# A change to a kernel

A Trainium2 kernel in raw Bass. Each change is traced through the code before it is run; then its result is given, and at the end why.

## The inputs

From the reference program:

~~~python
kernel_name = 'mk_macaron_d1_jaxref_r8_b83ca2'
~~~

The reference program's inputs, by name, type and shape:

~~~text
L0_attn_x: float32 [2, 1024, 256]
L0_attn_wq: float32 [256, 16, 128]
L0_attn_wk: float32 [256, 16, 128]
L0_attn_wv: float32 [256, 16, 128]
L0_attn_wo: float32 [16, 128, 256]
L0_ffn_gate_w: float32 [8, 256]
L0_ffn_w_up: float32 [704, 256]
L0_ffn_w_gate: float32 [704, 256]
L0_ffn_w_down: float32 [256, 704]
L0_ffn_up_A: float32 [8, 16, 256]
L0_ffn_up_B: float32 [8, 704, 16]
L0_ffn_gate_A: float32 [8, 16, 256]
L0_ffn_gate_B: float32 [8, 704, 16]
L0_ffn_down_A: float32 [8, 16, 704]
L0_ffn_down_B: float32 [8, 256, 16]
~~~

## The kernel

This version passes the check below. Parts that the changes do not touch are left out, as marked.

~~~python
from contextlib import ExitStack
import numpy as np
import concourse.bass as bass
from concourse import mybir
ALU = mybir.AluOpType
ACT = mybir.ActivationFunctionType
AX = mybir.AxisListType
F32 = mybir.dt.float32
F32R = mybir.dt.float32r
BF16 = mybir.dt.bfloat16
U32 = mybir.dt.uint32
I32 = mybir.dt.int32
# ... lines 13 to 20 left out
CHUNKS = TOKENS // CHUNK
CT = CHUNK // P
HEADS, HD = 16, 128
PAIRS = HEADS // 2
EXPERTS, RANK, HIDDEN = 8, 16, 704
ER = EXPERTS * RANK
FULL = HIDDEN // P
TAIL = HIDDEN - FULL * P
HT = FULL + 1
# ... lines 30 to 35 left out
OFF_A = KT * EXPERTS
BLOCK0 = OFF_A + KT * 2 * ER
BLOCK = 1152
AT_UP, AT_GATE, AT_LORA_UP, AT_LORA_GATE, AT_DOWN_A, AT_DOWN = 0, 256, 512, 640, 768, 896
TAIL_LORA_UP, TAIL_LORA_GATE, TAIL_DOWN_A, TAIL_DOWN, TAIL_DOWN_B = 256, 384, 512, 640, 896
FFN_COLS = BLOCK0 + HT * BLOCK
SPLITS = 1 + HT
EARLY_SPLITS = 4
MASK_ROWS = 4 * EXPERTS
ROUTE_CHAIN, ROUTE_MAX, ROUTE_SHIFTED, ROUTE_SUMMED = 12, 6, 7, 8
EX_M1, EX_D, EX_C1, EX_C2 = range(4)
EX_COLS = 4 * P
UM_UP, UM_UP_STEP, UM_GATE, UM_GATE_STEP = range(4)
U, G, S0, S1, D1, D2, OUT0, OUT1 = range(8)
MASK_BANK, SPREAD_BANKS = S0, [S1, S0, S1, S0]
FIRST_MASK_BANK, FIRST_SPREAD_BANKS = D1, [D2, D1, D2, D1]
LN_BANKS = [(U, G), (S0, S1), (D1, D2), (OUT0, OUT1)]
# ... lines 53 to 59 stand in the diff
T_LAG, PV_LAG, OUT_LAG = 2, 5, 8
ROPE_LAG = 2
PAIR_SPLITS_AT = {"o": 7, "v": 17, "k": 21, "q": 23}
DRAIN_STEPS = OUT_LAG + 1
EARLY_NORMS = 3
STATS_AT, STATS_STEP = [-11, -6, 6], [1, 1, 0]
NORM_AT, TURN_AT = [-1, 2, 7], [2, 3, 8]
DRAIN_SPLIT_AT, DRAIN_SPLITS = 3, EARLY_SPLITS
GROUPS_AT = [0, 1, 2, 3, 4, 6, 8, 10]
UNIT_GROUPS = 12
KINDS = ["v", "k", "q", "o"]
RAW_OF = {"k": 0, "q": 1, "v": 2, "o": 2}
def tile_groups(i):
    first = 1 - i % 2
    out = []
    while first <= i + 1 - i % 2:
        n = min(4, i + 2 - i % 2 - first)
# ... lines 77 to 79 left out
def build(nc, x_in, ffn_w, expand_w, attn_w, rope_w, out):
    with ExitStack() as ctx:
# ... lines 82 to 85 left out
        x_sb = sbuf(ctx, "x_sb", [P, TILES, D])
# ... lines 87 to 132 left out
        with ExitStack() as st:
# ... lines 134 to 136 left out
            for k in "kq":
# ... lines 138 to 147 left out
            for i in range(2):
                for kind in (q_h, q_l, k_h, k_l):
                    kind.append(sbuf(st, f"qk{i}_{len(q_h) + len(q_l) + len(k_h) + len(k_l)}", [P, SEQ], F32R))
# ... lines 151 to 211 left out
        dm_parts = sem("dm_parts")
# ... lines 213 to 215 left out
        out_done = sem("out_done")
        x_updated = sem("x_updated")
# ... lines 218 to 252 left out
        def rope_low_part(eng, index, u, k):
            eng.wait_ge(proj_high, index + 1)
            h, l = ((k_h, k_l), (q_h, q_l))[k % 2]
            cols = slice(512 * (k // 2), 512 * (k // 2) + 512)
            low(eng, l[u % 2][:, cols], rot[:, k % 2], h[u % 2][:, cols]).then_inc(proj_ready, 1)
# ... lines 258 to 283 left out
        def tile_at(p, t):
            return (p, t) if t >= 0 else (p - 1, t + STEPS)
# ... lines 286 to 290 left out
        def side_work(p, t, first, last):
            if t >= STEPS:
# ... lines 293 to 306 left out
        def misc_bank(t):
            return MISC_BANKS[t % SEQ_TILES] if t < STEPS else MISC_BANKS[-1]
        def rotation_to_end(p, t, first, last):
            if t < ROPE_LAG:
                work = None if first else side_work(p - 1, t - ROPE_LAG + STEPS, False, False)
# ... lines 312 to 314 left out
        def tile_of_step(p, t, lag, first):
            q, s = tile_at(p, t - lag)
            return None if (first and t < lag) or t - lag >= STEPS else (q, s)
# ... lines 318 to 337 left out
        def _(sp):
# ... lines 339 to 343 left out
            def load(p, kind):
                sp.dma_start(w_raw[RAW_OF[kind]][:], attn_w[p, KINDS.index(kind)]).then_inc(wa_loaded[kind], 16)
            def load_pair(p):
                for kind, last, count in (("k", "k", p), ("q", "q", p), ("v", "o", p), ("o", "v", p + 1)):
                    sp.wait_ge(wa_ready[last], count)
                    sp.nop(nofuse=True)
                    load(p, kind)
# ... lines 351 to 370 left out
            sp.wait_ge(scores_done, STEPS * PAIRS)
            load_expand()
            for c in range(CHUNKS - 1):
                sp.wait_ge(x_updated, 2 * (CHUNKS + c) + 2)
                sp.dma_start(out_view[c], chunk_tiles(c)).then_inc(stored, 16)
            for half in range(2):
                tiles = slice(CT // 2 * half, CT // 2 * half + CT // 2)
                sp.wait_ge(x_updated, 2 * (2 * CHUNKS - 1) + half + 1)
# ... lines 379 to 382 left out
        def _(pool):
# ... lines 384 to 392 left out
            def layer_norm(n, k=0):
                pool.wait_ge(ln_var, n + 1)
                pool.tensor_tensor(rstd[:, k], var_eps[:, k], minus_half[:], ALU.pow).then_inc(ln_rstd, 1)
# ... lines 396 to 415 left out
            def ffn_chunk(f, c):
                g = CHUNKS * f + c
                ahead = c < CHUNKS - 1
                for m in range(FULL):
                    if f == 0 and c > 0 and m == 2:
                        layer_norm(CHUNKS + c - 1)
                    if ahead and m == 4:
# ... lines 423 to 425 left out
                    if ahead and m == 3:
# ... lines 427 to 432 left out
            def ffn(f):
                if f == 0:
                    for c in range(CHUNKS):
                        layer_norm(c, c % 2)
                        if c == CHUNKS - 2:
                            split_ffn(f, 0)
                else:
                    layer_norm(2 * CHUNKS + EARLY_NORMS, EARLY_NORMS % 2)
# ... lines 441 to 450 left out
            def rope_sin(index, ch):
                pool.wait_ge(proj_swapped, index + 1)
                need(pool, proj_rot, index)
                pool.tensor_tensor(rot_sin[:], swapped[:], rope[:, 1, 512 * ch:512 * ch + 512], ALU.mult)\
                    .then_inc(proj_sin, 1)
            def attention(p, first, last):
                for t in range(STEPS + (DRAIN_STEPS if last else 0)):
                    q, s = tile_at(p, t - 1)
                    if s < STEPS and not (first and t == 0):
                        n = P * (s % SEQ_TILES + 1)
                        pool.wait_ge(inv_done, STEPS * q + s + 1)
                        pool.nop(nofuse=True)
                        pool.tensor_scalar(probs[s % 4][:, 0:n], probs[s % 4][:, 0:n], inv_sum[:, s % 4:s % 4 + 1], 1.0,
                                           ALU.mult, ALU.mult).then_inc(probs_ready, 1)
                    side = side_work(p, t, first, last)
                    if side and side[0] == "proj":
                        rope_sin(side[2], side[3] // 2)
                    turn = rotation_to_end(p, t, first, last)
                    if turn:
                        rope_low_part(pool, turn[2], turn[1], turn[3])
                    if last:
                        for c in range(EARLY_NORMS):
                            if t == STEPS + STATS_AT[c] + CT * STATS_STEP[c] + 1:
                                layer_norm(2 * CHUNKS + c, c % 2)
                        if 0 <= t - STEPS - DRAIN_SPLIT_AT - 1 < DRAIN_SPLITS:
# ... lines 476 to 487 stand in the diff
            attention(PAIRS - 1, False, True)
            ffn(1)
        @block.scalar
        def _(act):
            def split_ffn(f, n):
                act.wait_ge(w_loaded[n], 16 * (f + 1))
                at = block_cols(n)
                act.activation(w_h[:, at], w_in[:, at], ACT.Copy).then_inc(w_high, 1)
            def keep_logits(f, c):
                act.wait_ge(logitsT_done, 4 * f + c + 1)
                act.activation(logitsT(c), ps[0:EXPERTS, LOGIT_BANKS[c], :], ACT.Copy).then_inc(logitsT_kept, 1)
            def layer_norm_high(n, c, banks=(OUT0, OUT1)):
                for kt in range(KT):
                    act.wait_ge(xn_turned, KT * n + (kt + 1))
                    act.activation(xnT_h[:, kt, chunk_cols(c)], ps[:, banks[kt], :], ACT.Copy)\
                        .then_inc(xn_high, 1)
            def mask_high_part(g, bank):
# ... lines 505 to 522 left out
            def silu(g, m, j):
                rows, bank = (P, U) if m < FULL else (TAIL, G)
# ... lines 525 to 528 left out
            def hid_high_part(g, m, j):
                rows = P if m < FULL else TAIL
# ... lines 531 to 534 left out
            def mixed_high_part(g, m):
                rows = P if m < FULL else TAIL
# ... lines 537 to 543 left out
            def ffn_chunk(f, c):
                g = CHUNKS * f + c
                ahead = c < CHUNKS - 1
                for m in range(HT):
                    if ahead and m == 4:
# ... lines 549 to 551 left out
                    if ahead and m == 1:
                        mask_high_part(g + 1, MASK_BANK)
                    if ahead and m == 2:
                        keep_spread(g + 1, EX_C1, SPREAD_BANKS)
                    if f == 0 and c > 0 and m == 4:
                        layer_norm_high(CHUNKS + c - 1, c - 1, (S0, S1))
                    if m < FULL:
                        silu(g, m, 1)
                        hid_high_part(g, m, 0)
                    else:
                        if f == 0 and not ahead:
                            split_pair("k", 0)
                        hid_high_part(g, m, 0)
                        if f == 0 and not ahead:
                            split_pair("q", 0)
                            act.wait_ge(mixed_used, stage(g, FULL))
                            swap_halves(0, FIRST_PROJECTIONS[0])
                        silu(g, m, 1)
                    if ahead and m == 1:
                        keep_spread(g + 1, EX_M1, SPREAD_BANKS)
                        keep_spread(g + 1, EX_D, SPREAD_BANKS)
                    if ahead and m == 2:
                        keep_spread(g + 1, EX_C2, SPREAD_BANKS)
                    if ahead and m == 3:
                        um_high_part(g + 1, UM_UP)
                        um_high_part(g + 1, UM_UP_STEP)
                    if c == 0 and EARLY_SPLITS + m < SPLITS:
                        split_ffn(f, EARLY_SPLITS + m)
                    hid_high_part(g, m, 1)
                    if c > 0 and m == 0:
                        dm_high_part(g - 1)
# ... lines 583 to 588 stand in the diff
            def ffn(f):
                if f == 0:
                    for c in range(CHUNKS):
                        layer_norm_high(c, c, LN_BANKS[c])
                        split_ffn(f, c)
                        if c > 0:
                            keep_logits(f, c - 1)
                else:
                    layer_norm_high(2 * CHUNKS + EARLY_NORMS - 1, EARLY_NORMS - 1, LN_BANKS[EARLY_NORMS - 1])
                    act.wait_ge(y_added, 8 * PAIRS)
                    for c in range(EARLY_NORMS):
                        keep_logits(f, c)
                    layer_norm_high(2 * CHUNKS + EARLY_NORMS, EARLY_NORMS, LN_BANKS[EARLY_NORMS])
                keep_logits(f, CHUNKS - 1)
                act.wait_ge(expand_loaded, 16 * (f + 1))
                act.activation(expand[:].rearrange("p a b -> p (a b)"), expand_raw[:], ACT.Copy).then_inc(expand_ready, 1)
                act.wait_ge(route_chain, ROUTE_CHAIN * f + ROUTE_SHIFTED)
# ... lines 606 to 610 left out
            def split_pair(kind, p):
                act.wait_ge(wa_loaded[kind], 16 * (p + 1))
                if kind in "kq":
                    need(act, proj_done, 16 * p - (kind == "k"))
                elif kind == "v":
                    need(act, v_done, 8 * p)
                else:
                    need(act, y_done, 8 * p)
                act.activation(wa_h[kind][:].rearrange("p a b -> p (a b)"), w_raw[RAW_OF[kind]][:], ACT.Copy)\
                    .then_inc(wa_high[kind], 1)
# ... lines 621 to 625 left out
            def rope_high(index, u, k):
                act.wait_ge(proj_rot, index + 1)
                h = (k_h, q_h)[k % 2]
                act.activation(h[u % 2][:, 512 * (k // 2):512 * (k // 2) + 512], rot[:, k % 2], ACT.Copy)\
                    .then_inc(proj_high, 1)
# ... lines 631 to 634 left out
            def attention(p, first, last):
                for t in range(STEPS + (DRAIN_STEPS if last else 0)):
# ... lines 637 to 648 left out
                    if turn:
                        rope_high(turn[2], turn[1], turn[3])
# ... lines 651 to 656 left out
                    side = side_work(p, t, first, last)
                    if side and side[0] == "v":
                        value_high(side[2], side[1], side[3], misc_bank(t))
                    if t < STEPS:
                        view, a, n = score_view(t % 2, t % SEQ_TILES)
                        act.wait_ge(max_done, STEPS * p + t + 1)
# ... lines 663 to 665 left out
                                       bias=neg_max[:, t % 4:t % 4 + 1], scale=-1.0,
                                       accum_out=row_sum[:, t % 4:t % 4 + 1]).then_inc(exp_done, 1)
                    if first and t < 2:
                        rope_high(2 + t, 0, 2 + t)
                    if first and t == 0:
                        layer_norm_high(2 * CHUNKS - 1, CHUNKS - 1)
                    if side and side[0] == "proj":
                        swap_halves(side[2], misc_bank(t))
                    for kind, at in PAIR_SPLITS_AT.items():
                        if t == at and (kind == "o" or not last):
                            split_pair(kind, p + (kind != "o"))
                    if last:
                        for c in range(EARLY_NORMS):
                            if t == STEPS + TURN_AT[c] + 1:
                                layer_norm_high(2 * CHUNKS + c, c, LN_BANKS[c])
                        if 0 <= t - STEPS - DRAIN_SPLIT_AT < DRAIN_SPLITS:
                            if t == STEPS + DRAIN_SPLIT_AT:
# ... lines 683 to 689 stand in the diff
            split_pair("v", 0)
            swap_halves(3, FIRST_PROJECTIONS[3])
            attention(0, True, False)
            for p in range(1, PAIRS - 1):
                attention(p, False, False)
            attention(PAIRS - 1, False, True)
            ffn(1)
        @block.vector
        def _(dve):
            def layer_norm_stats(n, c, k=0):
                for tt in range(CT):
                    tile_stats(c, tt, k, tt == CT - 1)
                aggregate(n, k)
            def tile_stats(c, tt, k, is_last):
                ins = dve.bn_stats(stats[:, k, tt, :], x_sb[:, ds(CT * c + tt, 1), :].rearrange("p a d -> p (a d)"))
                if is_last:
                    ins.then_inc(ln_stats, 1)
            def aggregate(n, k):
                dve.wait_ge(ln_stats, n + 1)
                dve.nop(nofuse=True)
# ... lines 710 to 714 left out
            def layer_norm(n, c, k=0, dst=xn, ahead=0, tiles=range(CT)):
                if tiles[0] == 0:
                    dve.wait_ge(ln_rstd, n + 1)
                    need(dve, xn_turned, KT * (n - ahead))
                for tt in tiles:
                    ins = dve.tensor_scalar(dst[:, tt, :], x_sb[:, ds(CT * c + tt, 1), :].rearrange("p a d -> p (a d)"),
                                            mean_var[:, k, tt, 0:1], rstd[:, k, tt:tt + 1], ALU.subtract, ALU.mult)
                if tiles[-1] == CT - 1:
                    ins.then_inc(xn_ready, 1)
# ... lines 724 to 781 left out
            def update_x(g, c, banks=(0, 1)):
                for k in banks:
                    dve.wait_ge(out_done, 2 * g + (k + 1))
                    tiles = x_sb[:, ds(CT * c + 2 * k, 2), :].rearrange("p a d -> p (a d)")
                    dve.scalar_tensor_tensor(out=tiles, in0=ps[:, OUT0 + k, :], scalar=0.5, in1=tiles,
                                             op0=ALU.mult, op1=ALU.add).then_inc(x_updated, 1)
# ... lines 788 to 793 left out
            def mask_low_rank(g, s):
# ... lines 795 to 797 left out
                dve.tensor_tensor(part_sum[:, s % 2], ps[:, S1 if s < UM_GATE else S0, :], spread[:, g % 2, s % 2],
                                  ALU.mult).then_inc(um_raw, 1)
            def weigh_gate(g, m, j):
# ... lines 801 to 804 left out
                if m < FULL:
                    if m > 0:
                        dve.wait_ge(hid_low, 2 * FULL * g + 2 * m - 1 + j)
                    dve.wait_ge(gate_done, 2 * FULL * g + 2 * m + j + 1)
                    dve.tensor_tensor(hid[:, j], ps[:, G, :], spread[:, g % 2, EX_C1 + j], ALU.mult)\
                        .then_inc(gate_weighed, 1)
                else:
                    dve.wait_ge(hid_low, 2 * FULL * g + 2 * m - 1 + j)
                    dve.wait_ge(up_done, 2 * x + j + 1)
                    dve.tensor_tensor(hid[0:TAIL, j], ps[TAIL:2 * TAIL, G, :], spread[TAIL:2 * TAIL, g % 2, EX_C1 + j],
                                      ALU.mult).then_inc(gate_weighed, 1)
            def hidden(g, m, j):
                rows = P if m < FULL else TAIL
# ... lines 818 to 821 left out
            def mix(g, m):
                rows = P if m < FULL else TAIL
                x = stage(g, m)
                dve.wait_ge(hid_done, 2 * x + 2)
                if m > 0:
                    dve.wait_ge(mixed_low, FULL * g + m)
# ... lines 828 to 830 left out
            def tail_hid_low(g, j):
                dve.wait_ge(hid_high, 2 * stage(g, FULL) + j + 1)
                low(dve, hid_h[TAIL:P, j], hid[0:TAIL, j], hid_h[0:TAIL, j]).then_inc(tail_low, 1)
            def tail_mixed_low(g):
                dve.wait_ge(mixed_high, stage(g, FULL) + 1)
                low(dve, mixed_h[TAIL:P], mixed[0:TAIL], mixed_h[0:TAIL]).then_inc(tail_low, 1)
            def dm_part(g, j):
                dve.wait_ge(hid_used, 2 * stage(g, FULL) + j + 1)
                if j == 0:
                    dve.tensor_tensor(part_sum[:, 0], ps[:, D1, :], spread[:, g % 2, EX_M1], ALU.mult).then_inc(dm_parts, 1)
                else:
                    dve.scalar_tensor_tensor(out=part_sum[:, 1], in0=spread[:, g % 2, EX_D], scalar=0.0, in1=ps[:, D2, :],
                                             op0=ALU.max, op1=ALU.mult).then_inc(dm_parts, 1)
            def dm_sum(g):
                dve.wait_ge(dm_parts, 2 * g + 2)
# ... lines 846 to 854 left out
            def ffn_chunk(f, c):
                g = CHUNKS * f + c
                ahead = c < CHUNKS - 1
                norm = f == 0 and c > 0
                for m in range(HT):
                    if ahead and m == 0:
                        pad_mask(g + 1, c + 1)
                    if norm and m == 2:
                        dve.wait_ge(x_updated, 2 * g)
                        dve.nop(nofuse=True)
                        layer_norm_stats(CHUNKS + c - 1, c - 1)
                    if norm and m == 3:
                        layer_norm(CHUNKS + c - 1, c - 1)
                    if norm and m == 5:
                        layer_norm_low(CHUNKS + c - 1, c - 1, (S0, S1))
                    if ahead and m == 4:
                        mask_low_rank(g + 1, UM_GATE)
                        mask_low_rank(g + 1, UM_GATE_STEP)
                    weigh_gate(g, m, 0)
                    hidden(g, m, 0)
                    if c > 0 and m == 0:
                        dm_part(g - 1, 0)
                    if ahead and m == 1:
                        mask_low_part(g + 1, MASK_BANK)
                    if c > 0 and m == 1:
                        update_x(g - 1, c - 1)
# ... lines 881 to 891 stand in the diff
                    hidden(g, m, 1)
                    if c > 0 and m == 0:
                        dm_part(g - 1, 1)
                        dm_sum(g - 1)
                    mix(g, m)
                    if c > 0 and m == 0:
                        dm_low_part(g - 1)
                    if m == FULL:
                        tail_hid_low(g, 1)
# ... lines 901 to 916 stand in the diff
                    dve.memset(cm_pad[:], 0.0)
                    for c in range(CHUNKS + 1):
                        if c < CHUNKS:
                            dve.wait_ge(x_loaded[c], 16)
                            if c == 0:
                                dve.wait_ge(consts_made, 5)
                            layer_norm_stats(c, c, c % 2)
                        if c > 0:
                            layer_norm(c - 1, c - 1, (c - 1) % 2, xn_of(c - 1, 0), min(c - 1, 1))
                        if c > 1:
                            layer_norm_low(c - 2, c - 2, LN_BANKS[c - 2])
                else:
                    dve.wait_ge(y_added, 8 * PAIRS)
                    dve.nop(nofuse=True)
                    last = 2 * CHUNKS + EARLY_NORMS
                    layer_norm_stats(last, EARLY_NORMS, EARLY_NORMS % 2)
                    dve.memset(cm_pad[:], 0.0)
                    layer_norm_low(last - 1, EARLY_NORMS - 1, LN_BANKS[EARLY_NORMS - 1])
                    layer_norm(last, EARLY_NORMS, EARLY_NORMS % 2, xn_of(EARLY_NORMS, 1), 1)
# ... lines 936 to 940 left out
            def split_pair(kind, p):
                dve.wait_ge(wa_high[kind], p + 1)
                low(dve, wa_l[kind][:].rearrange("p a b -> p (a b)"), w_raw[RAW_OF[kind]][:],
                    wa_h[kind][:].rearrange("p a b -> p (a b)")).then_inc(wa_ready[kind], 1)
            def rope_cos(index, k, bank):
                dve.wait_ge(proj_done, index + 1)
                need(dve, proj_ready, index - 1)
                dve.tensor_tensor(rot[:, k % 2], ps[:, bank, :], rope[:, 0, 512 * (k // 2):512 * (k // 2) + 512],
                                  ALU.mult).then_inc(proj_cos, 1)
            def rope_sum(index, k):
                dve.wait_ge(proj_cos, index + 1)
                dve.wait_ge(proj_sin, index + 1)
                dve.tensor_tensor(rot[:, k % 2], rot[:, k % 2], rot_sin[:], ALU.add).then_inc(proj_rot, 1)
# ... lines 954 to 957 left out
            def invert_sum(p, t, first):
                tile = tile_of_step(p, t, 1, first)
                if tile:
                    q, s = tile
                    dve.wait_ge(exp_done, STEPS * q + s + 1)
                    dve.reciprocal(inv_sum[:, s % 4:s % 4 + 1], row_sum[:, s % 4:s % 4 + 1]).then_inc(inv_done, 1)
            def norm_early(n, c, d):
                k = c % 2
                if d == STATS_AT[c]:
                    dve.wait_ge(y_added, 8 * PAIRS - (6, 4, 2)[c])
                    dve.nop(nofuse=True)
# ... lines 969 to 973 left out
                if d == NORM_AT[c]:
                    if c == 0:
                        dve.wait_ge(proj_ready, UNITS * 4 * PAIRS)
                        dve.wait_ge(scores_done, STEPS * PAIRS - SEQ_TILES)
                    elif c == 1:
                        dve.wait_ge(scores_done, STEPS * PAIRS)
                    layer_norm(n, c, k, xn_of(c, 1), min(c, 1))
                if d == TURN_AT[c] + 1:
                    layer_norm_low(n, c, LN_BANKS[c])
            def attention(p, first, last):
                for t in range(STEPS + (DRAIN_STEPS if last else 0)):
                    y = out_of_step(p, t, OUT_LAG + 1, first)
                    if y:
                        b, c, index, _ = y
                        tiles = x_sb[:, SEQ_TILES * b + 2 * c:SEQ_TILES * b + 2 * c + 2, :].rearrange("p a d -> p (a d)")
                        dve.wait_ge(y_done, index + 1)
                        need(dve, y_added, index - 3)
                        dve.tensor_tensor(tiles, ps[:, misc_bank(t - 1), :], tiles, ALU.add).then_inc(y_added, 1)
                    turn = rotation_to_end(p, t, first, last)
                    if turn:
                        rope_sum(turn[2], turn[3])
                    if t % 2 == 1:
                        invert_sum(p, t, first)
                    if t < STEPS:
                        view, a, n = score_view(t % 2, t % SEQ_TILES)
                        dve.wait_ge(scores_done, STEPS * p + t + 1)
                        dve.nop(nofuse=True)
                        dve.tensor_tensor_reduce(out=view, in0=view,
                                                 in1=causal[:, SEQ - a * n:].rearrange("p (a n) -> p a n", a=a),
                                                 scale=-SCALE, scalar=HUGE, op0=ALU.add, op1=ALU.min,
                                                 accum_out=neg_max[:, t % 4:t % 4 + 1]).then_inc(max_done, 1)
                    if first and t < 2:
                        rope_sum(2 + t, 2 + t)
                        rope_low_part(dve, 2 + t, 0, 2 + t)
                    if first and t == 0:
                        layer_norm_low(2 * CHUNKS - 1, CHUNKS - 1)
                    tile = tile_of_step(p, t, T_LAG + 1, first)
                    if tile:
                        q, s = tile
                        i = s % SEQ_TILES
                        half = P * (i % 2)
                        for n, (slot, count) in enumerate(tile_groups(i)):
                            dve.wait_ge(pT_high, groups_before(q, s) + n + 1)
                            bank = T_BANK + (GROUPS_AT[i] + n) % 2
                            low(dve, pT_l[i // 2 % 2][:, slot:slot + count, half:half + P],
                                ps[:, bank, 0:P * count].rearrange("p (a b) -> p a b", a=count),
                                pT_h[i // 2 % 2][:, slot:slot + count, half:half + P]).then_inc(pT_ready, 1)
                    side = side_work(p, t, first, last)
                    if side and side[0] == "proj":
                        rope_cos(side[2], side[3], misc_bank(t))
                    elif side:
                        value_low(side[2], side[1], side[3], misc_bank(t))
                    chunk = chunk_of_step(p, t, PV_LAG + 1, first)
                    if chunk:
                        u, c, index, _, _ = chunk
                        h, l = ((oA_h[:, 256 * c:256 * c + 256], oA_l[:, 256 * c:256 * c + 256]) if u % 2 == 0
                                else (oB_h[:, c % 2], oB_l[:, c % 2]))
                        dve.wait_ge(o_high, index + 1)
                        low(dve, l, ps[:, PV_BANK, 0:256], h).then_inc(o_ready, 1)
                    if t % 2 == 0:
                        invert_sum(p, t, first)
                    for kind, at in PAIR_SPLITS_AT.items():
                        if t == at + 1 and (kind == "o" or not last):
                            split_pair(kind, p + (kind != "o"))
                    if last:
# ... lines 1039 to 1048 stand in the diff
                attention(p, False, False)
            attention(PAIRS - 1, False, True)
            ffn(1)
        @block.tensor
        def _(pe):
            def product(dst, w, x, start, stop, skip=False):
                pe.matmul(dst, w[0], x[0], start=start, stop=False, skip_group_check=skip)
                pe.matmul(dst, w[0], x[1], start=False, stop=False, skip_group_check=skip)
                return pe.matmul(dst, w[1], x[0], start=False, stop=stop, skip_group_check=skip)
            def xnT(kt, cols):
                return xnT_h[:, kt, cols], xnT_l[:, kt, cols]
            def layer_norm(n, src=xn, banks=(OUT0, OUT1)):
                pe.wait_ge(xn_ready, n + 1)
                for kt in range(KT):
                    if banks == (OUT0, OUT1):
                        need(pe, xnT_ready, KT * n - (KT - 1) + kt)
                    for tt in range(CT):
                        ins = pe.transpose(ps[:, banks[kt], P * tt:P * tt + P], src[:, tt, P * kt:P * kt + P], ident[:])
                    ins.then_inc(xn_turned, 1)
# ... lines 1068 to 1086 left out
            def bank_free(bank):
                if bank in bank_user:
                    kind, index = bank_user[bank]
                    pe.wait_ge({"proj": proj_swapped, "v": v_ready, "o": y_added}[kind], index + 1)
                elif bank == MISC_BANKS[-1]:
                    pe.wait_ge(xnT_ready, KT * 2 * CHUNKS)
            def project(index, u, k, bank):
                kind = "kq"[k % 2]
                h, l = wa_h[kind], wa_l[kind]
                head, b, at = u % 2, u // 2, 512 * (k // 2)
                cols = slice(SEQ * b + at, SEQ * b + at + 512)
                bank_free(bank)
# ... lines 1099 to 1103 left out
            def low_rank_products(g, c, gate):
                for kt in range(KT):
                    ins = product(ps[:, (S1, S0)[gate], :], (w_a(w_h, kt, gate), w_a(w_l, kt, gate)),
# ... lines 1107 to 1129 left out
            def down_a(g, m, j):
                if m < FULL:
                    pe.wait_ge(hid_low, 2 * FULL * g + 2 * m + j + 1)
                    ins = product(ps[:, D1 + j, :], (in_block(w_h, m, AT_DOWN_A), in_block(w_l, m, AT_DOWN_A)),
                                  (hid_h[:, j], hid_l[:, j]), m == 0, False)
                else:
                    pe.wait_ge(tail_low, 3 * g + j + 1)
                    pe.matmul(ps[:, D1 + j, :], in_block(w_h, m, TAIL_DOWN_A), hid_h[:, j], start=False, stop=False)
                    ins = pe.matmul(ps[:, D1 + j, :], in_block(w_l, m, TAIL_DOWN_A), hid_h[:, j], start=False, stop=True)
                ins.then_inc(hid_used, 1)
            def down(g, m):
                if m < FULL:
                    pe.wait_ge(mixed_low, FULL * g + m + 1)
                else:
                    pe.wait_ge(tail_low, 3 * g + 3)
                for tt in range(CT):
                    tok = slice(P * tt, P * tt + P)
                    dst = ps[:, OUT0 + tt // 2, D * (tt % 2):D * (tt % 2) + D]
                    if m < FULL:
# ... lines 1149 to 1156 left out
            def down_b(g):
                pe.wait_ge(dm_low, g + 1)
                for tt in range(CT):
                    cols = slice(P * tt, P * tt + P)
                    ins = product(ps[:, OUT0 + tt // 2, D * (tt % 2):D * (tt % 2) + D], (dm_h[:, cols], dm_l[:, cols]),
                                  (in_block(w_h, FULL, TAIL_DOWN_B, D), in_block(w_l, FULL, TAIL_DOWN_B, D)),
# ... lines 1163 to 1165 left out
            def slot_a(f, c, m):
# ... lines 1167 to 1177 left out
                if f == 0 and c > 0 and m == 4:
# ... lines 1179 to 1182 left out
                    layer_norm(CHUNKS + c - 1, xn, (S0, S1))
# ... lines 1184 to 1196 left out
            def ffn_chunk(f, c):
                g = CHUNKS * f + c
                for m in range(HT):
                    x = stage(g, m)
                    if c > 0 or m > 0:
                        before = (g, m - 1) if m > 0 else (g - 1, FULL)
# ... lines 1203 to 1206 left out
                    if m < FULL:
                        if before:
                            pe.wait_ge(silu_done, 2 * x if m > 0 else 2 * x - 2)
                            base(U, m, AT_UP, c)
                        lora(U, g, m, AT_LORA_UP, UM_UP).then_inc(up_done, 1)
                        if before:
# ... lines 1213 to 1215 left out
                            base(G, m, AT_GATE, c)
                        lora(G, g, m, AT_LORA_GATE, UM_GATE).then_inc(gate_done, 1)
# ... lines 1218 to 1225 left out
                        lora(U, g, m, AT_LORA_UP, UM_UP_STEP).then_inc(up_done, 1)
# ... lines 1227 to 1229 left out
                        lora(G, g, m, AT_LORA_GATE, UM_GATE_STEP).then_inc(gate_done, 1)
                        slot_b(f, c, m)
                        if m == 1 and c > 0:
                            pe.wait_ge(x_updated, 2 * g)
                        if before:
                            down(*before)
                    else:
                        pe.wait_ge(gate_weighed, 2 * x)
                        base(G, m, AT_UP, c)
                        lora(G, g, m, TAIL_LORA_UP, UM_UP, stop=False)
                        lora(G, g, m, TAIL_LORA_GATE, UM_GATE).then_inc(up_done, 1)
# ... lines 1241 to 1250 left out
                        lora(G, g, m, TAIL_LORA_UP, UM_UP_STEP, stop=False)
                        lora(G, g, m, TAIL_LORA_GATE, UM_GATE_STEP).then_inc(up_done, 1)
                        if last and f == 1:
                            down(*before)
            def first_projection(k):
                if k < 2:
                    pe.wait_ge(wa_ready["kq"[k]], 1)
                project(k, 0, k, FIRST_PROJECTIONS[k])
            def ffn(f):
                if f == 0:
                    pe.wait_ge(consts_made, 5)
                if f == 0:
                    for c in range(CHUNKS):
                        layer_norm(c, xn_of(c, 0), LN_BANKS[c])
                        if c > 0:
                            router_logits(f, c - 1)
                else:
# ... lines 1268 to 1270 left out
                    layer_norm(2 * CHUNKS + EARLY_NORMS, xn_of(EARLY_NORMS, 1), LN_BANKS[EARLY_NORMS])
# ... lines 1272 to 1278 left out
                base(U, 0, AT_UP, 0)
                base(G, 0, AT_GATE, 0)
                turn_mask(first, FIRST_MASK_BANK)
                pe.wait_ge(expand_ready, f + 1)
                pe.wait_ge(mask_high, first + 1)
                spread_out(first, EX_M1, FIRST_SPREAD_BANKS)
                pe.wait_ge(mask_low, first + 1)
                spread_out(first, EX_D, FIRST_SPREAD_BANKS)
                spread_out(first, EX_C1, FIRST_SPREAD_BANKS)
                spread_out(first, EX_C2, FIRST_SPREAD_BANKS)
                for c in range(CHUNKS):
                    ffn_chunk(f, c)
                last = first + CHUNKS - 1
                if f == 0:
                    pe.wait_ge(xnT_ready, KT * (2 * CHUNKS - 1))
                    first_projection(1)
                    first_projection(2)
                for j in range(2):
# ... lines 1297 to 1302 stand in the diff
                bank_free(bank)
                for half in range(2):
                    tok = SEQ * b + P * (2 * k + half)
                    for kt in range(KT):
                        ins = product(ps[:, bank, 256 * half:256 * half + 256], xnT(kt, slice(tok, tok + P)),
                                      (wa_h["v"][:, kt, :], wa_l["v"][:, kt, :]), kt == 0, kt == KT - 1)
                ins.then_inc(v_done, 1)
                bank_user[bank] = "v", index
            def side(p, t, first, last):
                work = side_work(p, t, first, last)
                if not work:
                    return
                kind, what, index, k = work
                if kind == "proj":
                    if t >= STEPS - SEQ_TILES and k < 2:
                        pe.wait_ge(wa_ready["kq"[k % 2]], p + 2)
                    project(index, what, k, misc_bank(t))
                else:
                    if first and t < SEQ_TILES and k == 0:
                        pe.wait_ge(wa_ready["v"], 1)
                    if t >= STEPS - SEQ_TILES and k == 0:
                        pe.wait_ge(wa_ready["v"], p + 2)
                    values(index, what, k, misc_bank(t))
            def scores(p, t, first):
                u, i = unit_of(t)
# ... lines 1328 to 1333 stand in the diff
                    pe.wait_ge(proj_ready, 4 * (UNITS * p + u) + 2 + i // 2)
                for part_at in range(a):
                    dst = ps[:, 2 * (t % 2) + part_at, 0:n]
                    keys = slice(n * part_at, n * part_at + n)
                    rows = slice(P * i, P * i + P)
                    ins = product(dst, (q_h[u % 2][:, rows], q_l[u % 2][:, rows]),
                                  (k_h[u % 2][:, keys], k_l[u % 2][:, keys]), True, True)
                ins.then_inc(scores_done, 1)
# ... lines 1342 to 1347 stand in the diff
                    for k in range(count):
                        kt = 2 * (i // 2) + 1 - (slot + k)
                        ins = pe.transpose(ps[:, bank, P * k:P * k + P], probs[s % 4][:, P * kt:P * kt + P], ident[:])
                    ins.then_inc(turned, 1)
            def weigh(u, c, index, q, s, first_unit):
                pe.wait_ge(pT_ready, groups_through(q, s))
                need(pe, o_ready, index)
                if first_unit:
                    pe.wait_ge(v_ready, c + 1)
                elif c == 0 and u % 2 == 0:
                    pe.wait_ge(v_ready, 4 * (2 * q + u // 2) + 4)
                head, b = u % 2, u // 2
                order = [1, 0] + list(range(2, 2 * c + 2))
                for slot in order:
                    kt = 2 * c + 1 - slot
                    w = tuple(v[:, b, kt, HD * head:HD * head + HD] for v in (v_h, v_l))
                    q = slice(P if slot == 0 else 0, 2 * P)
                    ins = product(ps[:, PV_BANK, q], w, (pT_h[c % 2][:, slot, q], pT_l[c % 2][:, slot, q]),
                                  slot == order[0], slot == order[-1], skip=True)
                ins.then_inc(pv_done, 1)
            def project_out(b, c, index, q, bank):
                if c == 0 and b == 0:
                    pe.wait_ge(wa_ready["o"], q + 1)
                pe.wait_ge(o_ready, 16 * q + 8 * b + 4 + c + 1)
                bank_free(bank)
                for half in range(2):
                    at = slice(256 * c + P * half, 256 * c + P * half + P)
                    for head in range(2):
                        o = ((oA_h[:, at], oA_l[:, at]) if head == 0 else
                             tuple(v[:, c % 2, P * half:P * half + P] for v in (oB_h, oB_l)))
                        ins = product(ps[:, bank, 256 * half:256 * half + 256], o,
                                      (wa_h["o"][:, head, :], wa_l["o"][:, head, :]), head == 0, head == 1)
                ins.then_inc(y_done, 1)
                bank_user[bank] = "o", index
            def attention(p, first, last):
# ... lines 1383 to 1393 stand in the diff
                    y = out_of_step(p, t, OUT_LAG, first)
                    if y:
                        project_out(*y, misc_bank(t))
                    tile = tile_of_step(p, t, T_LAG, first)
                    if tile:
                        turn(*tile)
                    for c in range(EARLY_NORMS if last else 0):
                        if t == STEPS + TURN_AT[c]:
                            if c == 0:
                                pe.wait_ge(exp_done, STEPS * PAIRS)
                            if c == 2:
                                pe.wait_ge(pT_ready, UNITS * UNIT_GROUPS * PAIRS)
                            layer_norm(2 * CHUNKS + c, xn_of(c, 1), LN_BANKS[c])
            ffn(0)
            attention(0, True, False)
            for p in range(1, PAIRS - 1):
                attention(p, False, False)
            attention(PAIRS - 1, False, True)
            ffn(1)
def pack_ffn(gate_w, w_up, w_gate, w_down, up_A, up_B, gate_A, gate_B, down_A, down_B):
    def by_kt(a):
        return a.reshape(KT, P, -1).transpose(1, 0, 2)
    def rows(a, m):
        if m < FULL:
            return a[P * m:P * m + P]
        return np.concatenate([a[P * FULL:], a[P * FULL:]], axis=0)
# ... lines 1420 to 1426 left out
    for m in range(FULL):
        cols = slice(P * m, P * m + P)
        parts += [by_kt(up[:, cols]), by_kt(gate[:, cols]), up_b[:, cols], gate_b[:, cols], rows(down_a, m), rows(down, m)]
    cut = FULL * P
    none = np.zeros((ER, TAIL), up_b.dtype)
    parts += [by_kt(np.concatenate([up[:, cut:], gate[:, cut:]], axis=1)),
              np.concatenate([up_b[:, cut:], none], axis=1), np.concatenate([none, gate_b[:, cut:]], axis=1),
              rows(down_a, FULL), rows(down, FULL), down_B.transpose(0, 2, 1).reshape(ER, D)]
# ... lines 1435 to 1460 left out
def kernel(**inputs):
# ... lines 1462 to 1474 left out
    args = [nc.dram_tensor(n, a.shape, mybir.dt.from_np(a.dtype), kind="ExternalInput").ap() for n, a in arrays.items()]
    out = nc.dram_tensor("out", (TOKENS, D), F32, kind="ExternalOutput").ap()
# ... lines 1477 to 1479 left out
~~~

## The check

Each version is built for the chip and then run in the instruction-level simulator with its race detector on. The run must end, and the outputs must be finite and agree with the reference within bounds. A version can fail by a data race, a semaphore race, a deadlock, NaN or inf, wrong values, a read of memory that it has not written, or a refusal by the build. The simulator fills memory that was never written with NaN and refuses most reads of bytes that still belong to an earlier tile. The race detector takes semaphore waits and drains, with what follows from them, as order. Queue order serves between TensorE's matmuls and transposes, except in the row-tile case below; on another engine it does not order a compute instruction's write after an earlier compute instruction's read, whatever the distance. It also counts as data races, when nothing orders them, two engines on one PSUM bank and 32-partition quadrant, reads included; two matmuls from different row tiles of one tiling mode into one bank and quadrant; and two Pool instructions in which different Q7 cores both read or both write the same 16 partitions, the cores being counted from each operand's start partition. A wait on an engine's compute instruction covers its earlier compute instructions. Most reads of SBUF or PSUM bytes last written under another tensor's name are refused, padding included.

## Change 1, to the kernel above

~~~diff
--- before.py
+++ after.py
@@ -53,7 +53,7 @@
 LOGIT_BANKS = [U, G, D2, U]
 TURNED_BANKS = [D1, D1, D1, OUT0]
 T_BANK, PV_BANK = 4, 6
-FIRST_PROJECTIONS = [U, S0, S1, G]
+FIRST_PROJECTIONS = [U, S1, S0, D1]
 MISC_BANKS = [1, 3, 7, 3, 7, 7, 7, 7]
 UNITS = 4
 STEPS = UNITS * SEQ_TILES
@@ -476,12 +476,9 @@
                             split_ffn(1, t - STEPS - DRAIN_SPLIT_AT - 1)
             ffn(0)
             pool.wait_ge(rope_loaded, 16)
-            rope_sin(0, 0)
-            rope_low_part(pool, 0, 0, 0)
-            rope_sin(1, 0)
+            for k in range(4):
+                rope_sin(k, k // 2)
             layer_norm(2 * CHUNKS - 1)
-            rope_sin(2, 1)
-            rope_sin(3, 1)
             attention(0, True, False)
             for p in range(1, PAIRS - 1):
                 attention(p, False, False)
@@ -583,6 +580,7 @@
                     mixed_high_part(g, m)
                 if not ahead and f == 0:
                     act.activation(table_scratch[:], minus_half[:, 0:1], ACT.Exp)
+                    rope_high(0, 0, 0)
                     swap_halves(1, FIRST_PROJECTIONS[1])
                 if not ahead:
                     dm_high_part(g)
@@ -683,7 +681,6 @@
                                 act.wait_ge(scores_done, STEPS * PAIRS)
                             split_ffn(1, t - STEPS - DRAIN_SPLIT_AT)
             ffn(0)
-            rope_high(0, 0, 0)
             rope_high(1, 0, 1)
             swap_halves(2, FIRST_PROJECTIONS[2])
             act.wait_ge(out_done, 2 * CHUNKS)
@@ -881,11 +878,12 @@
                     if ahead and m == 3:
                         mask_low_rank(g + 1, UM_UP)
                         mask_low_rank(g + 1, UM_UP_STEP)
+                    if m == FULL and f == 0 and not ahead:
+                        split_pair("k", 0)
                     if m == FULL:
                         tail_hid_low(g, 0)
                     if m == FULL and f == 0 and not ahead:
-                        for kind in "kq":
-                            split_pair(kind, 0)
+                        split_pair("q", 0)
                         dve.wait_ge(rope_loaded, 16)
                         rope_cos(0, 0, FIRST_PROJECTIONS[0])
                     weigh_gate(g, m, 1)
@@ -901,16 +899,19 @@
                         tail_mixed_low(g)
                 if not ahead:
                     if f == 0:
+                        rope_sum(0, 0)
                         rope_cos(1, 1, FIRST_PROJECTIONS[1])
                     for j in range(2):
                         dm_part(g, j)
                     dm_sum(g)
                     if f == 0:
-                        rope_sum(0, 0)
+                        rope_low_part(dve, 0, 0, 0)
                     dm_low_part(g)
                     if f == 0:
+                        rope_cos(2, 2, FIRST_PROJECTIONS[2])
                         rope_sum(1, 1)
-                        rope_cos(2, 2, FIRST_PROJECTIONS[2])
+                        rope_low_part(dve, 1, 0, 1)
+                        rope_cos(3, 3, FIRST_PROJECTIONS[3])
                     update_x(g, c)
             def ffn(f):
                 if f == 0:
@@ -1039,10 +1040,8 @@
                         for c in range(EARLY_NORMS):
                             norm_early(2 * CHUNKS + c, c, t - STEPS)
             ffn(0)
-            rope_low_part(dve, 1, 0, 1)
-            rope_cos(3, 3, FIRST_PROJECTIONS[3])
+            split_pair("v", 0)
             layer_norm_stats(2 * CHUNKS - 1, CHUNKS - 1)
-            split_pair("v", 0)
             layer_norm(2 * CHUNKS - 1, CHUNKS - 1, dst=xn_last)
             attention(0, True, False)
             for p in range(1, PAIRS - 1):
@@ -1297,6 +1296,7 @@
                     down_a(last, FULL, j)
                 down(last, FULL)
                 if f == 0:
+                    pe.wait_ge(dm_parts, 2 * last + 1)
                     first_projection(3)
                 down_b(last)
             def values(index, b, k, bank):
@@ -1328,6 +1328,8 @@
                 view, a, n = score_view(t % 2, i)
                 if not (first and t < 2):
                     pe.wait_ge(exp_done, STEPS * p + t - 1)
+                elif t == 1:
+                    bank_free(FIRST_PROJECTIONS[2])
                 if i in (4, 5):
                     bank_free(2 * (t % 2) + 1)
                 if i % 4 == 0:
@@ -1342,6 +1344,8 @@
             def turn(q, s):
                 i = s % SEQ_TILES
                 pe.wait_ge(probs_ready, STEPS * q + s + 1)
+                if q == 0 and s == 0:
+                    bank_free(FIRST_PROJECTIONS[3])
                 for n, (slot, count) in enumerate(tile_groups(i)):
                     need(pe, pT_ready, groups_before(q, s) + n - 1)
                     bank = T_BANK + (GROUPS_AT[i] + n) % 2
@@ -1383,11 +1387,14 @@
                 if not first:
                     bank_user.update({1: ("proj", 16 * p), 3: ("v", 8 * p + 1), 7: ("v", 8 * p + 3)})
                 for t in range(STEPS + (DRAIN_STEPS if last else 0)):
-                    if t < STEPS:
+                    if first and t == 0:
+                        side(p, t, first, last)
                         scores(p, t, first)
-                    side(p, t, first, last)
-                    if first and t == 0:
                         layer_norm(2 * CHUNKS - 1, xn_last)
+                    else:
+                        if t < STEPS:
+                            scores(p, t, first)
+                        side(p, t, first, last)
                     chunk = chunk_of_step(p, t, PV_LAG, first)
                     if chunk:
                         weigh(*chunk, first and chunk[0] == 0)
~~~

### Trace

1. The hunks in order.
- `FIRST_PROJECTIONS` goes from banks 0, 2, 3, 1 to 0 (U), 3 (S1), 2 (S0), 4 (D1).
- Pool, after `ffn(0)`: `rope_sin(0..3)` now run in a row with `layer_norm(2 * CHUNKS - 1)` behind them; `rope_low_part(pool, 0, 0, 0)` is gone. Semaphores: `proj_swapped`, `proj_rot`, `proj_sin`, `ln_var`, `ln_rstd`.
- ACT: `rope_high(0, 0, 0)` moves into the last chunk, ahead of `swap_halves(1, ...)` (`proj_high`).
- DVE, m == FULL: `split_pair("k", 0)` comes before `tail_hid_low(g, 0)`, with "q" after it.
- DVE chunk end: `rope_sum(0)` and both low parts move in, and `rope_cos(2)` and `rope_cos(3)` stand here (`rot`, `proj_cos`, `proj_rot`, `proj_ready`).
- DVE, after `ffn(0)`: `split_pair("v", 0)` comes before the statistics.
- PE: a `dm_parts` wait before `first_projection(3)`; `bank_free` in `scores` at t = 1 and in `turn` at (0, 0); at t = 0 of the first pair `side` runs before `scores`.

2. Banks. LN_BANKS has four entries, indexed by chunk, so CHUNKS = 4, and the last chunk has g = 3. Is bank 3 or 2 still busy when projections 1 and 2 write? Normalisation 6 was turned into `(S0, S1)`. PE waits `xnT_ready, KT * (2 * CHUNKS - 1)`, which covers normalisations 0..6, and the spread into S0/S1 happens only with `ahead`. Closed by that wait.

3. Bank D1 for projection 3. `dm_part(3, 0)` reads D1 and makes the 7th increment of `dm_parts`; PE waits `2 * last + 1` = 7. `dm_part(3, 1)` reads D2, another bank. The wait orders the read before the write. Could this wait starve? `dm_part(3, 0)` needs `hid_used`, from `down_a`, which PE issues earlier. In front of it DVE has `rope_cos(1)`, needing `proj_done` 2, and projection 1 is also earlier on PE. No cycle.

4. Chunk end on ACT and DVE. DVE's `rope_sum(0, 0)` waits `proj_cos` 1 (its own, at m == FULL) and `proj_sin` 1 (Pool `rope_sin(0)`, after `swap_halves(0)`, which ACT issues in stage FULL). It stands behind `tail_mixed_low`, whose `mixed_high` ACT produces before its new `rope_high(0)`. Then `rope_high(0)` sees `proj_rot` 1 and gives `proj_high` 1, which `rope_low_part(dve, 0, 0, 0)` waits for. `dm_high_part` on ACT is behind `swap_halves(1)`, whose projection is done; the DVE `dm_low_part` follows. No cycle in this part.

5. Does `rope_cos(2)` overwrite `rot[:, 0]` too early? It has `need(dve, proj_ready, index - 1)` = 1, the increment of low part 0, which itself followed `proj_high` 1. `rope_cos(3)` needs `proj_ready` 2, which low part 1 gives just before. Both old readers of each `rot` half are covered.

6. `rope_sum(1, 1)` now stands after `rope_cos(2)`. It waits `proj_cos` 2 and `proj_sin` 2. Pool `rope_sin(1)` needs `proj_swapped` 2 and `proj_rot` 1, both available. `rope_sum(1)` raises `proj_rot` to 2; ACT `rope_high(1)` follows `dm_high_part` and raises `proj_high` to 2; DVE's low part 1 passes. `rope_cos(3)` needs `proj_done` 4, given by projection 3 in D1. `update_x(3, 3)` then waits on `out_done` from `down_b`, next on PE.

7. Pool, by hand, with values after `ffn(0)`.
- `rope_sin(0, 0)`: `proj_swapped` 1, `proj_rot` 0 needed. Passes.
- `rope_sin(1, 0)`: `proj_swapped` 2, `proj_rot` 1. Passes.
- `rope_sin(2, 1)`: `proj_swapped` 3 from `swap_halves(2)`, `proj_rot` 2 from `rope_sum(1, 1)`. Passes.
- `rope_sin(3, 1)`: `proj_swapped` 4 from `swap_halves(3)`; then `need(pool, proj_rot, index)` asks for `proj_rot` 3, since `rot_sin` is one buffer and sum 2 has to read it first.

8. Who gives the third `proj_rot`? Its producer is `rope_sum`, on DVE. The chunk end issues only indices 0 and 1. Index 2 comes from `if first and t < 2: rope_sum(2 + t, 2 + t)` in `attention`, at t = 0. Does DVE reach it without Pool? Before it stand, after `ffn(0)`: `split_pair("v", 0)`, `layer_norm_stats(7, 3)`, and `layer_norm(7, 3, dst=xn_last)`. The last has `tiles=range(CT)`, so `tiles[0] == 0` and `dve.wait_ge(ln_rstd, n + 1)` asks for `ln_rstd` 8.

9. Who gives `ln_rstd` 8? Only Pool's `layer_norm` increments it in the printed lines. Numbers 0..3 come in `ffn(0)`'s opening, 4, 5, 6 in chunks 1..3 at m == 2, and number 7 is `layer_norm(2 * CHUNKS - 1)`, now placed after `rope_sin(3, 1)`. Number 8 and beyond belong to the last pair. So the 8th increment is behind the wait for `proj_rot` 3.

10. The cycle is closed: Pool stands at `rope_sin(3)` waiting for `proj_rot` 3; DVE stands at `layer_norm(7)` waiting for `ln_rstd` 8; each one's increment is behind the other's wait. Pool's NX issues in order (the Trainium skill describes the GpSimdE and VectorE queues as strict FIFO), so no later instruction can overtake. In the old order `layer_norm` stood before `rope_sin(2)` and `rope_sin(3)`, so DVE got its rstd first and reached `rope_sum(2)`.

11. Can `need` be harmless? Its body is among the omitted lines; every use, such as `need(dve, proj_ready, index - 1)` with index 0, fits a wait that is skipped when the count is not positive. With count 3 it waits. Were it no wait, the rewrite of `rot_sin` by `rope_sin(3, 1)` would have no protection, so this reading is the one the passing code requires.

12. Remaining places. In `scores` at t = 1, `bank_free` of bank 2 waits `proj_swapped` 3; in `turn`, bank 4 waits `proj_swapped` 4, which ACT gives before its attention loop. Swapped side and scores at t = 0: projection 4 goes to bank 1, no longer a first projection, so no conflict is visible. PE's `scores` at t = 0 waits for the first two `proj_ready`, and its `layer_norm(2 * CHUNKS - 1, xn_last)` then waits for DVE's normalisation 7, so PE cannot free DVE or Pool from the cycle.

13. Weighing: the bank moves and `rot` reuse are ordered by waits. The Pool order against DVE's last normalisation is a cycle on every schedule, met before any attention result exists. Forecast: the run stops in a deadlock between Pool's `rope_sin(3, 1)` and DVE's `layer_norm(7)`.

Verdict before the run: it deadlocks (chance of passing: 4 in 100).

### Result

The version failed with a data race.

~~~text
RaceCondition: Single-core race (core 0)
READ(x_sb) without proper synchronization with prior op WRITE(x_sb) which is DVE instruction #342, but this READ is only synchronized with DVE instructions through #340.
Prior Instruction I-6477 : DVE TensorScalarPtr wait:S[out_done]>=7 out=[dt.float32@x_sb_set+3072:[[4096, 128], [1, 512]]] in=[dt.float32@ps_set+3072:[[4096, 128], [1, 512]], 0.5, dt.float32@x_sb_set+3072:[[4096, 128], [1, 512]]] op0=AluOpType.mult reverse0=False op1=AluOpType.add reverse1=False apply_transpose=False is_tensor_scalar_addr=False is_scalar_tensor_tensor=True is_tensor_tensor_scan=False negate_second_output=False  update:S[x_updated]++1
Current Instruction I-6482 : DVE BNStats out=[dt.float32@stats_set:[[48, 128], [1, 6]]] in=[dt.float32@x_sb_set+3072:[[4096, 128], [1, 256]]] 
~~~

## Trying a fix

The message names the DVE `bn_stats` of the last chunk reading `x_sb` from offset 3072, tile 12. `update_x(3, 3)` with k = 0 wrote it as DVE #342, while the read is ordered only through #340. Before the change, `rope_cos(3, 3, ...)` stood between them, and its `need(dve, proj_ready, index - 1)` waited for low part 1, issued after both updates. The change moves both ahead of `update_x`; the wait inside `split_pair("v", 0)` covers neither update. The repair needs a wait for `x_updated` 8, the two increments of each of four chunks, with the `nop` used at the other statistics. Trace steps 8 to 10 also found a real cycle: `rope_sin(3, 1)` needs `proj_rot` 3, DVE needs `ln_rstd` 8 first. Pool's normalisation must stand before `rope_sin(3, 1)`.

~~~diff
--- before.py
+++ after.py
@@ -477,7 +477,8 @@
             ffn(0)
             pool.wait_ge(rope_loaded, 16)
-            for k in range(4):
+            for k in range(3):
                 rope_sin(k, k // 2)
             layer_norm(2 * CHUNKS - 1)
+            rope_sin(3, 1)
             attention(0, True, False)
             for p in range(1, PAIRS - 1):
@@ -1042,4 +1043,6 @@
             ffn(0)
             split_pair("v", 0)
+            dve.wait_ge(x_updated, 2 * CHUNKS)
+            dve.nop(nofuse=True)
             layer_norm_stats(2 * CHUNKS - 1, CHUNKS - 1)
             layer_norm(2 * CHUNKS - 1, CHUNKS - 1, dst=xn_last)
~~~

The `x_updated` wait orders both updates before the statistics. Its eighth increment comes from `update_x(3, 3)`, already issued, so it cannot starve. Pool's rstd now precedes the wait for `proj_rot` 3, so DVE can pass its normalisation and issue sum 2. Of `proj_rot`, `rope_sin(2, 1)` needs only 2, from the chunk end. The remaining risk is a hidden fault in the bank moves or in the left-out `swap_halves`; the printed waits look sufficient. Chance of passing: 82 in 100.

The patched version passed the check.

The pass confirms that the two hunks together suffice in the simulator; the patched version was not run on a chip. The `x_updated` wait cures the race. No run tested the Pool hunk alone or showed the cycle. "must stand before" is too strong: an earlier `rope_sum(2, 2)` on DVE would also break it. The opening statistics have no `nop`. Given up: four `rope_sin` calls in a row, and `rope_sin(3, 1)` ahead of the normalisation.

## Why change 1 failed

DVE queue order does not show an earlier write complete: a same-engine read on DVE after a write needs a wait that covers the write or an explicit drain. That is the checker's rule. Before the change a wait meant for `rot` gave this order by accident. The Trainium skill's VectorE page agrees, but says one intervening DVE op removed the measured staleness, and `split_pair("v", 0)` intervenes. Harm on a chip is therefore unclear.

The trace in hindsight. Step 8 went wrong. It lists `layer_norm_stats(7, 3)` only as an instruction on the way to the `ln_rstd` wait and never asks who orders its reads of `x_sb`. Step 5 checked the moved `rope_cos(3)` for its hazard on `rot`, and step 6 for its `proj_done` wait, without asking what its wait had covered in the old place. The in-chunk code shows the need: `dve.wait_ge(x_updated, 2 * g)` stands before `layer_norm_stats(CHUNKS + c - 1, c - 1)`, and no such wait stood after `ffn(0)`.

Step 13's forecast of a deadlock missed that the statistics come before DVE's wait for `ln_rstd` 8, so the race is met first. The cycle of steps 7 to 10 holds on the printed lines, with `need` read as a wait, but no run showed it. The patched version lacks it, since Pool's `layer_norm` stands before `rope_sin(3, 1)`.

Two slips do not bear on the failure. Step 1 says that `rope_sum(0)` moves into the chunk end, but it stood there already and only moves earlier. Step 9 gives every normalisation from number 8 on to the last pair, but number 11, `layer_norm(2 * CHUNKS + EARLY_NORMS, ...)`, is in `ffn(1)`.

To carry over. When a block with a wait on its own engine's semaphore is moved ahead of a write, check which later same-engine reads of that write relied on the wait, and recheck the order of every read it leaves behind.
